# A change to a kernel

A Trainium2 kernel in raw Bass. Each change is traced through the code before it is run; then its result is given, and at the end why.

## The inputs

From the reference program:

~~~python
kernel_name = 'mk_perceiver_d1_seqx_r4_1c950a'
~~~

The reference program's inputs, by name, type and shape:

~~~text
x: float32 [64, 64, 256]
ctx_1024: float32 [64, 256, 256]
L0_xattn_Wq: float32 [256, 256]
L0_xattn_bq: float32 [256]
L0_xattn_Wkv: float32 [512, 256]
L0_xattn_bkv: float32 [512]
L0_xattn_q_gamma: float32 [16]
L0_xattn_q_beta: float32 [16]
L0_xattn_k_gamma: float32 [16]
L0_xattn_k_beta: float32 [16]
L0_xattn_Wproj: float32 [256, 256]
L0_xattn_bproj: float32 [256]
L0_attn_Wq: float32 [256, 256]
L0_attn_bq: float32 [256]
L0_attn_Wk: float32 [256, 256]
L0_attn_bk: float32 [256]
L0_attn_Wv: float32 [256, 256]
L0_attn_bv: float32 [256]
L0_attn_Wo: float32 [256, 256]
L0_attn_bo: float32 [256]
L0_attn_J_attn: float32 [16, 16, 16]
L0_attn_lambda_attn: float32 []
L0_ffn_router_w: float32 [256, 16]
L0_ffn_gate_w: float32 [16, 256, 128]
L0_ffn_up_w: float32 [16, 256, 128]
L0_ffn_down_w: float32 [16, 128, 256]
L0_ffn_shared_gate_w: float32 [256, 256]
L0_ffn_shared_up_w: float32 [256, 256]
L0_ffn_shared_down_w: float32 [256, 256]
~~~

## The kernel

This version passes the check below. Parts that the changes do not touch are left out, as marked.

~~~python
from contextlib import ExitStack
import numpy as np
import concourse.bass as bass
from concourse import mybir
ALU = mybir.AluOpType
ACT = mybir.ActivationFunctionType
AX = mybir.AxisListType
F32 = mybir.dt.float32
BF16 = mybir.dt.bfloat16
F32R = mybir.dt.float32r
I32 = mybir.dt.int32
U32 = mybir.dt.uint32
P = 128
DIM = 256
H, HD = 16, 16
B, N, M = 64, 64, 256
TOK = B * N
TILES = TOK // P
KD = DIM // P
HG = P // HD
G = H // HG
QG = 4
HP = H // 2
E, F = 16, 128
PAIRS = 2 * TOK
SLOTS = PAIRS // P + E
DEEP = 4
EPS = 1e-5
MASKED = -1e30
MAGIC = 1597463007.0
C_XT, C_Q = 1, 2
C_K, C_V = (0, 3), (4, 5)
C_USES, C_BANKS = 6, 2
A_QT, A_KT = 0, (1, 2)
A_MAX = 3
A_S = 11
A_OT = 19
A_USES, A_BANKS = 20, 2
B_XT, B_QK, B_V, B_QJ = 0, 1, 2, 3
B_S, B_PT, B_O = (4, 5), (6, 7), (8, 9)
B_WO, B_HT, B_GU, B_ST, B_Y = 10, 11, 12, 13, 14
B_USES, B_BANKS = 15, 3
class Event:
    def __init__(self, sem, k=1, per=1):
        self.sem, self.k, self.per = sem, k, per
    def of(self, tile):
        return tile * self.per + self.k
def freed(eng, event, tile, buffers=1):
    if not isinstance(tile, int) or tile >= buffers:
        eng.wait_ge(event.sem, tile * event.per + (event.k - buffers * event.per))
def ahead(eng, event, j, lag):
    if not isinstance(j, int) or j >= lag:
        eng.wait_ge(event.sem, event.of(j - lag))
def column(t, j):
    return t[:, j:j + 1] if isinstance(j, int) else t[:, bass.ds(j, 1)]
def row(t, j):
    return t[:, j, :] if isinstance(j, int) else t[:, bass.ds(j, 1), :].rearrange("p o m -> p (o m)")
def block_of(t, j):
    return t[j] if isinstance(j, int) else t[bass.ds(j, 1), :, :].rearrange("o p m -> p (o m)")
def perceiver_block(nc, w, out):
    x, ctxT = w["x"], w["ctxT"]
    with ExitStack() as ctx:
        def sb(name, shape, dt=F32):
            return ctx.enter_context(nc.sbuf_tensor(name, shape, dt))
        def sem(name):
            return ctx.enter_context(nc.semaphore(name))
# ... lines 67 to 70 left out
        wa = {n: sb("wa_" + n, [P, KD, DIM]) for n in "qkvo"}
        jmix = sb("jmix", [P, QG, P])
        w_route = sb("w_route", [P, KD, E])
        ws_gu = sb("ws_gu", [P, KD, 2 * DIM])
        ws_down = sb("ws_down", [P, KD, DIM])
        cols = sb("cols", [P, 15])
# ... lines 77 to 83 left out
        before = sb("before", [P, P])
# ... lines 85 to 125 left out
        x1T = sb("x1T", [P, KD, P])
# ... lines 127 to 178 left out
        rows_d = nc.dram_tensor("normalised_rows", (TOK, DIM), F32, kind="Internal").ap()
        base_d = nc.dram_tensor("rows_without_experts", (TOK, DIM), F32, kind="Internal").ap()
        y_d = nc.dram_tensor("expert_rows", (SLOTS * P, DIM), F32, kind="Internal").ap()
        ringC = ctx.enter_context(nc.psum_tensor("ringC", [P, C_BANKS, 512], F32))
        ringA = ctx.enter_context(nc.psum_tensor("ringA", [P, A_BANKS, 512], F32))
        oA = ctx.enter_context(nc.psum_tensor("oA", [P, 512], F32))
        ringB = ctx.enter_context(nc.psum_tensor("ringB", [P, B_BANKS, 512], F32))
        def bankA(u):
            return ringA[:, u % A_BANKS, :]
        def bankC(u):
            return ringC[:, u % C_BANKS, :]
        def bankB(u):
            return ringB[:, u % B_BANKS, :]
        def ring(name, banks, uses):
            full = [sem(f"full{name}{k}") for k in range(banks)]
            free = [sem(f"free{name}{k}") for k in range(banks)]
            return ([Event(full[u % banks], u // banks + 1, uses // banks) for u in range(uses)],
                    [Event(free[u % banks], u // banks + 1, uses // banks) for u in range(uses)])
        fullC, freeC = ring("C", C_BANKS, C_USES)
        fullA, freeA = ring("A", A_BANKS, A_USES)
        fullB, freeB = ring("B", B_BANKS, B_USES)
        def claim(pe, free, banks, u, tile):
            if u >= banks:
                pe.wait_ge(free[u - banks].sem, free[u - banks].of(tile))
            else:
                freed(pe, free[u + len(free) - banks], tile)
        def claimA(pe, u, tile):
            claim(pe, freeA, A_BANKS, u, tile)
        def claimC(pe, u, tile):
            claim(pe, freeC, C_BANKS, u, tile)
        def claimB(pe, u, tile):
            claim(pe, freeB, B_BANKS, u, tile)
        x1_ready, x2_ready, su_ready, qkT_ready = freeA[A_OT], freeB[B_WO], freeB[B_GU], freeB[B_QK]
# ... lines 212 to 227 left out
        out_done = [sem(f"out_done{c}") for c in range(DEEP)]
        ctx_in = [sem(f"ctx_in{k}") for k in range(KD)]
        def chain(name, *steps):
            one = sem(name)
            return {n: Event(one, k + 1, len(steps)) for k, n in enumerate(steps)}
        ev = {}
        for ln in "abc":
            ev.update(chain(f"{ln}_norm", f"{ln}_stats", f"{ln}_meanvar", f"{ln}_veps"))
            ev.update(chain(f"{ln}_rstd", f"{ln}_rstd"))
        ev.update(chain("newton", "s_eps", "s_shift", "newton_y0", *(f"newton_{s}" for n in range(3)
                        for s in (f"t{n}", f"u{n}", f"y{n + 1}"))))
        ev.update(chain("k_sq", "k_sq01", "k_sq23"))
        ev.update(chain("k_sum", "k_sum01", "k_sum23"))
        ev.update(chain("kn_ready", "kn01_ready", "kn23_ready"))
        ev.update(chain("qbdb_ready", "qbdb0_ready", "qbdb1_ready"))
        ev.update(chain("qbd_ready", "qbd0_ready", "qbd1_ready"))
        ev.update(chain("shift_ready", "shift0_ready", "shift1_ready"))
        ev.update(chain("pv", "pv0", "pv1", "pv2", "pv3"))
        ev.update(chain("heads_out", "rz0", "onlo0", "on0_ready", "rz1", "onlo1", "on1_ready"))
        ev.update(chain("z2", "z2_ready", "rz2_ready"))
        for n in ("ct_ready ct_rest_ready xn_ready xres_ready q_sq q_sum qn_ready x1n_ready x1b_ready q4_ready"
                  " oT_ready proj_full hT_ready route_full mx2_ready sh_ready ex_ready pn_ready h_ready th_ready sg_ready").split():
            ev.update(chain(n, n))
        for n in ("hot_ready hot_used ids_copied rows_turned rowsT_ready gu_ready eth_ready esg_ready esu_ready"
                  " esu_turned esuT_ready y_summed y_ready pos_copied half_summed res_ready").split():
            ev.update(chain(n, n))
        def bank(k):
            return ringC[:, k, :] if k < 2 else ringA[:, k - 2, :] if k < 4 else oA[:, :] if k == 4 else ringB[:, k - 5, :]
        block = ctx.enter_context(nc.Block())
        def rounds(eng, count, body, drain=0):
            for c in range(DEEP):
                body(c, c, 0)
            with eng.Fori(1, count // DEEP) as n:
                for c in range(DEEP):
                    body(n * DEEP + c, c, n)
            for c in range(drain):
                body(count + c, c, count // DEEP)
        def tiles(eng, step):
            for e in range(5):
                step(*(e - lag if e >= lag else None for lag in range(5)), (e - 1) % 2)
            with eng.Fori(2, TILES // 2 - 1) as n:
                for odd in range(2):
                    step(*(n * 2 + (odd + 1 - lag) for lag in range(5)), odd)
            for e in range(TILES - 1, TILES + 4):
                step(*(e - lag if e - lag < TILES else None for lag in range(5)), (e - 1) % 2)
# ... lines 273 to 275 left out
        def _(sp):
            def load(dst, src, done=weights_in):
                sp.dma_start(dst, src).then_inc(done, 16)
            def halves(name):
                return w[name].rearrange("(k p) n -> p k n", p=P)
            def load_cross_weights():
                load(cols[:, :], w["cols"])
                load(rows[:, :, :], w["rows"].partition_broadcast(P))
                load(wx_kv_in, halves("wx_kv"))
                load(wx_q[:, :, :], halves("wx_q"))
                load(wx_o[:, :, :], w["wx_o"])
                load(wa["o"][:, :, :], halves("wa_o"))
                load(ident[:, :], w["ident"])
                load(headmask[:, :], w["headmask"])
            def load_self_weights():
                for dst, name in ((wa["q"], "wa_q"), (wa["k"], "wa_k"), (wa["v"], "wa_v"), (w_route, "w_route"),
                                  (ws_down, "ws_down")):
                    load(dst[:, :, :], halves(name), self_weights_in)
                load(ws_gu[:, :, 0:DIM], halves("ws_gate"), self_weights_in)
                load(ws_gu[:, :, DIM:2 * DIM], halves("ws_up"), self_weights_in)
                load(jmix[:, :, :], w["jmix"], self_weights_in)
                load(quadmask[:, :], w["quadmask"], self_weights_in)
                load(causal[:, :], w["causal"], self_weights_in)
            def load_expert_weights():
                load(before[:, :], w["before"], expert_weights_in)
                load(numbers[:, :], w["numbers"].partition_broadcast(P), expert_weights_in)
                load(lane_no[:, :], w["lane_no"], expert_weights_in)
                load(w_down[:, :, :], w["e_down"].rearrange("e f d -> f e d"), expert_weights_in)
                for k in range(KD):
                    for half, name in enumerate(("e_gate", "e_up")):
                        load(w_gu[:, k, :, half * F:(half + 1) * F], w[name][:, k * P:(k + 1) * P, :].rearrange("e p f -> p e f"),
                             expert_weights_in)
            def load_tile(c):
                freed(sp, ev["ct_rest_ready"], c)
                for k in range(KD):
                    here = ctx_d[c, k] if isinstance(c, int) else \
                        ctx_d[bass.ds(c, 1), k, :, :, :].rearrange("o p b m -> p (o b) m")
                    sp.dma_start(ct_in[:, k, :, :], here).then_inc(ctx_in[k], 16)
                freed(sp, ev["xn_ready"], c)
                freed(sp, ev["xres_ready"], c)
                sp.dma_start(xt[:, :], block_of(x_d, c)).then_inc(x_in, 16)
            def step(e, c, a, b, d, s):
                if e is not None:
                    load_tile(e)
                if isinstance(e, int) and e == 0:
                    load_self_weights()
                if isinstance(e, int) and e == 2:
                    load_expert_weights()
                if d is not None:
                    sp.wait_ge(ev["h_ready"].sem, ev["h_ready"].of(d))
                    sp.dma_start(block_of(rows_t, d), h[:, :]).then_inc(h_out, 16)
                    sp.wait_ge(freeB[B_Y].sem, freeB[B_Y].of(d))
                    sp.dma_start(block_of(base_t, d), base[:, :]).then_inc(base_out, 16)
            rows_t = rows_d.rearrange("(t p) d -> t p d", p=P)
# ... lines 330 to 334 left out
            def store_y(j, c, n):
                sp.wait_ge(ev["y_ready"].sem, ev["y_ready"].of(j))
                sp.dma_start(block_of(y_t, j), y[:, c, :]).then_inc(y_out[c], 16)
            rounds(sp, SLOTS, store_y)
            def store_out(t, c, n):
                ahead(sp, ev["half_summed"], t, DEEP)
                sp.dma_start(base4[:, c, :], block_of(base_t, t)).then_inc(base_in[c], 16)
                if not isinstance(t, int) or t >= 2:
                    store_last(t - 2, (c - 2) % DEEP, n)
            def store_last(t, c, n):
                sp.wait_ge(ev["res_ready"].sem, ev["res_ready"].of(t))
                sp.dma_start(block_of(out_t, t), res[:, c, :]).then_inc(out_done[c], 16)
# ... lines 347 to 353 left out
        def _(pe):
# ... lines 355 to 360 left out
            def context_product(c, s, u, jj, part, halves=(0, 1)):
                if 0 in halves:
                    claimC(pe, u, c)
                if u == C_K[0] and 0 in halves:
                    pe.wait_ge(ev["ct_rest_ready"].sem, ev["ct_rest_ready"].of(c))
                for half in halves:
                    j = 2 * jj + half
# ... lines 368 to 373 left out
                if 1 in halves:
                    mm.then_inc(fullC[u].sem, 1)
            def turn(claim_, u, bank, full, src, tile):
                claim_(pe, u, tile)
                for k in range(KD):
                    mm = pe.transpose(bank(u)[:, k * P:(k + 1) * P], src[:, k * P:(k + 1) * P], ident[:, :])
                mm.then_inc(full[u].sem, 1)
            def project(claim_, u, bank, full, lhs, rhs, tile, n=DIM):
                claim_(pe, u, tile)
                for k in range(KD):
                    mm = pe.matmul(bank(u)[:, 0:n], lhs(k), rhs[:, k, 0:n], start=(k == 0), stop=(k == 1))
                mm.then_inc(full[u].sem, 1)
            def keys_turned(a, g):
                claimA(pe, A_KT[g], a)
                if g == 0:
                    pe.wait_ge(ev["kn23_ready"].sem, ev["kn23_ready"].of(a))
                for j in range(4):
                    mm = pe.transpose(bankA(A_KT[g])[:, j * P:(j + 1) * P], kn[:, j, g * P:(g + 1) * P], ident[:, :])
                mm.then_inc(fullA[A_KT[g]].sem, 1)
            def rough_scores(a, rounds_):
                for r in rounds_:
                    b, g, half = r // 4, r // 2 % 2, r % 2
                    u = A_MAX + r
                    claimA(pe, u, a)
                    if r == 0:
                        pe.wait_ge(freeA[A_KT[1]].sem, freeA[A_KT[1]].of(a))
                    if r in (0, 2):
                        pe.wait_ge(ev[f"qbdb{g}_ready"].sem, ev[f"qbdb{g}_ready"].of(a))
                    for c in range(2):
                        hh = 4 * half + 2 * c
                        mm = pe.matmul(bankA(u)[:, c * M:(c + 1) * M], qbdb[:, g, b, hh:hh + 2, :].rearrange("p a n -> p (a n)"),
                                       kTb[:, g, b * M:(b + 1) * M], start=True, stop=True)
                    mm.then_inc(fullA[u].sem, 1)
            def scores(a, r):
                b, g, mc = r // 4, r // 2 % 2, r % 2
                u = A_S + r
                claimA(pe, u, a)
                pe.matmul(bankA(u), kT[:, g, b * M + mc * P:b * M + (mc + 1) * P],
                          qbd[:, g, b, :, :].rearrange("p a n -> p (a n)"), start=True, stop=False)
                pe.wait_ge(ev[f"shift{b}_ready"].sem, ev[f"shift{b}_ready"].of(a))
                pe.matmul(bankA(u), negones[:, :], shift[:, b, 4 * g:4 * g + 4, :].rearrange("p a n -> p (a n)"),
                          start=False, stop=True).then_inc(fullA[u].sem, 1)
            def weighted(a, q):
                b, g = q // 2, q % 2
                pe.wait_ge(freeA[A_S + 2 * q + 1].sem, freeA[A_S + 2 * q + 1].of(a))
                if q == 0:
                    freed(pe, ev["on1_ready"], a)
                if q == 2:
                    pe.wait_ge(ev["on0_ready"].sem, ev["on0_ready"].of(a))
                for p4 in range(4):
                    hp = 4 * g + p4
                    for mc in range(2):
                        mm = pe.matmul(oA[:, hp * 34:hp * 34 + 33], pt[:, q % 2, mc, p4 * P:(p4 + 1) * P],
                                       va[:, 2 * b + mc, hp, 0:33], start=(mc == 0), stop=(mc == 1))
                mm.then_inc(ev[f"pv{q}"].sem, 1)
            def heads_turned(a):
                claimA(pe, A_OT, a)
                for b in range(2):
                    pe.wait_ge(ev[f"on{b}_ready"].sem, ev[f"on{b}_ready"].of(a))
                    mm = pe.transpose(bankA(A_OT)[:, b * P:(b + 1) * P], on[:, b, :, :].rearrange("p a d -> p (a d)"), ident[:, :])
                mm.then_inc(fullA[A_OT].sem, 1)
            def self_qk(b):
                if isinstance(b, int) and b == 0:
                    pe.wait_ge(self_weights_in, 16 * 10)
                claimB(pe, B_QK, b)
                pe.wait_ge(freeB[B_XT].sem, freeB[B_XT].of(b))
                for s, wt in enumerate((wa["q"], wa["k"])):
                    for g in range(G):
                        at = (s * G + g) * P
                        for k in range(KD):
                            mm = pe.matmul(bankB(B_QK)[:, at:at + P], wt[:, k, g * P:(g + 1) * P], x1T[:, k, :],
                                           start=(k == 0), stop=(k == 1))
                mm.then_inc(fullB[B_QK].sem, 1)
            def self_mix(b):
                if isinstance(b, int) and b == 0:
                    pe.wait_ge(self_weights_set, 1)
                claimB(pe, B_QJ, b)
                pe.wait_ge(ev["q4_ready"].sem, ev["q4_ready"].of(b))
                for q4 in range(QG):
                    mm = pe.matmul(bankB(B_QJ)[:, q4 * P:(q4 + 1) * P], jmix[:, q4, :], qk4[:, 0, q4, :], start=True, stop=True)
                mm.then_inc(fullB[B_QJ].sem, 1)
            def self_scores(b, g):
                claimB(pe, B_S[g], b)
                pe.wait_ge(bdt_ready.sem, bdt_ready.of(b))
                pe.wait_ge(qkT_ready.sem, qkT_ready.of(b))
                for p4 in range(4):
                    q4, j = 2 * g + p4 // 2, p4 % 2
                    for bb in range(2):
                        at = (p4 * 2 + bb) * N
                        mm = pe.matmul(bankB(B_S[g])[:, at:at + N],
                                       bd[:, q4, bb, 2 * j:2 * j + 2, :].rearrange("p a n -> p (a n)"),
                                       qk4[:, 1, q4, bb * N:(bb + 1) * N], start=True, stop=True)
                mm.then_inc(fullB[B_S[g]].sem, 1)
            def probs_turned(b, g):
                claimB(pe, B_PT[g], b)
                pe.wait_ge(ev["pn_ready"].sem, ev["pn_ready"].of(b))
                for p4 in range(4):
                    hp = 4 * g + p4
                    mm = pe.transpose(bankB(B_PT[g])[:, p4 * P:(p4 + 1) * P],
                                      pn[:, 2 * hp:2 * hp + 2, :].rearrange("p a n -> p (a n)"), ident[:, :])
                mm.then_inc(fullB[B_PT[g]].sem, 1)
            def self_weighted(b, bb):
                claimB(pe, B_O[bb], b)
                if bb == 0:
                    pe.wait_ge(freeB[B_V].sem, freeB[B_V].of(b))
                    pe.wait_ge(freeB[B_PT[1]].sem, freeB[B_PT[1]].of(b))
                pe.matmul(bankB(B_O[bb])[0:32, 0:HD], v2[:, 0, 0, :], v2[:, 0, 0, 0:HD], start=True, stop=True)
                lo = bb * N
                for g in range(G):
                    for odd in range(2):
                        for p4 in range(4):
                            hp = 4 * g + p4
                            mm = pe.matmul(bankB(B_O[bb])[32 * p4:32 * p4 + 32, g * N:(g + 1) * N],
                                           v2[lo:lo + N, hp, odd, :], pT[lo:lo + N, hp, odd * N:(odd + 1) * N],
                                           start=(odd == 0), stop=(odd == 1))
                mm.then_inc(fullB[B_O[bb]].sem, 1)
            def step(e, c, a, b, d, s):
                if c is not None:
                    context_product(c, s, C_K[0], 0, 0, (0,))
                if d is not None:
                    pe.wait_ge(su_ready.sem, su_ready.of(d))
                    turn(claimB, B_ST, bankB, fullB, su, d)
                if c is not None:
                    context_product(c, s, C_K[0], 0, 0, (1,))
                if d is not None:
                    pe.wait_ge(freeB[B_ST].sem, freeB[B_ST].of(d))
                    project(claimB, B_Y, bankB, fullB, lambda k: suT[:, k, :], ws_down, d)
                if b is not None:
                    pe.wait_ge(ev["x1n_ready"].sem, ev["x1n_ready"].of(b))
                    turn(claimB, B_XT, bankB, fullB, x1n, b)
                if a is not None:
                    rough_scores(a, (0, 1))
                if b is not None:
                    self_qk(b)
                if c is not None:
                    pe.wait_ge(ev["xn_ready"].sem, ev["xn_ready"].of(c))
                    turn(claimC, C_XT, bankC, fullC, xn, c)
                if a is not None:
                    rough_scores(a, (2, 3))
                if b is not None:
                    project(claimB, B_V, bankB, fullB, lambda k: x1T[:, k, :], wa["v"], b)
                if a is not None:
                    rough_scores(a, (4,))
                if c is not None:
                    pe.wait_ge(freeC[C_XT].sem, freeC[C_XT].of(c))
                    project(claimC, C_Q, bankC, fullC, lambda k: xnT[:, k, :], wx_q, c)
                if a is not None:
                    rough_scores(a, (5,))
                    rough_scores(a, (6, 7))
                if b is not None:
                    self_mix(b)
                if a is not None:
                    for r in range(4):
                        scores(a, r)
                    weighted(a, 0)
                if b is not None:
                    self_scores(b, 0)
                    self_scores(b, 1)
                if a is not None:
                    weighted(a, 1)
                    scores(a, 4)
                    scores(a, 5)
                if c is not None:
                    context_product(c, s, C_K[1], 1, 0)
                if a is not None:
# ... lines 539 to 564 left out
                if c is not None:
                    pe.wait_ge(ev["qn_ready"].sem, ev["qn_ready"].of(c))
                    turn(claimA, A_QT, bankA, fullA, qn, c)
                if b is not None:
# ... lines 569 to 590 left out
            def place(t, c, n):
                for k in range(2):
                    q = 2 * (c % 2) + k
                    if k == 0:
                        pe.wait_ge(ev["hot_ready"].sem, ev["hot_ready"].of(t))
                    mm = pe.matmul(bank(2)[:, 0:2 * SLOTS], at_slot[:, q, :], at_column[:, q, :], start=False, stop=False,
                                   skip_group_check=True)
                mm.then_inc(ev["hot_used"].sem, 1)
# ... lines 599 to 604 left out
                def now(lag):
                    i = j - lag
                    return not isinstance(i, int) or 0 <= i < SLOTS, i, (c - lag) % DEEP
# ... lines 608 to 641 left out
        def _(act):
            act.wait_ge(weights_set, 1)
            def values(c, jj):
                u = C_V[jj]
                act.wait_ge(fullC[u].sem, fullC[u].of(c))
                if jj == 0:
                    freed(act, ev["pv3"], c)
                act.activation(va[:, 2 * jj:2 * jj + 2, :, 0:32],
                               bankC(u).rearrange("p (j h d) -> p j h d", j=2, d=32), ACT.Copy).then_inc(freeC[u].sem, 1)
            def squares(c, jj):
                u = C_K[jj]
                act.wait_ge(freeC[u].sem, freeC[u].of(c))
                freed(act, ev[("k_sum01", "k_sum23")[jj]], c)
                act.activation(ksq[:, 2 * jj:2 * jj + 2, :], kc[:, 2 * jj:2 * jj + 2, :], ACT.Square)\
                    .then_inc(ev[("k_sq01", "k_sq23")[jj]].sem, 1)
            def exponential(a, r):
                act.wait_ge(fullA[A_S + r].sem, fullA[A_S + r].of(a))
                q = r // 2
                if r % 2 == 0:
                    if q >= 2:
                        act.wait_ge(ev[f"pv{q - 2}"].sem, ev[f"pv{q - 2}"].of(a))
                    else:
                        freed(act, ev[f"pv{q + 2}"], a)
                act.activation(pt[:, q % 2, r % 2, :], bankA(A_S + r), ACT.Exp).then_inc(freeA[A_S + r].sem, 1)
            def rows_of(dst, bank_, full, done, b):
                act.wait_ge(full.sem, full.of(b))
                act.copy(dst[:, :, :].rearrange("p k n -> p (k n)"), bank_[:, 0:DIM]).then_inc(done.sem, 1)
            def keys_in(c, g):
                act.wait_ge(fullA[A_KT[g]].sem, fullA[A_KT[g]].of(c))
                if g == 0:
                    freed(act, fullA[A_S + 7], c)
                act.activation(kT[:, g, :], bankA(A_KT[g]), ACT.Identity, bias=cols[:, 3:4], scale=cols[:, 2:3])
                act.activation(kTb[:, g, :], bankA(A_KT[g]), ACT.Identity, bias=cols[:, 3:4], scale=cols[:, 2:3])\
                    .then_inc(freeA[A_KT[g]].sem, 1)
            def queries_or_keys(b, side, done):
                act.wait_ge(fullB[B_QK].sem, fullB[B_QK].of(b))
                freed(act, fullB[B_S[1]], b)
                for q4 in range(QG):
                    g, lo = q4 // 2, q4 % 2 * (P // 2)
                    raw = bankB(B_QK)[lo:lo + P // 2, (side * G + g) * P:(side * G + g + 1) * P]
                    bias = cols[lo:lo + P // 2, 4 + 2 * side + g:5 + 2 * side + g]
                    quarter = cols[lo:lo + P // 2, 13 + g:14 + g]
                    act.activation(qk4[P // 2:P, side, q4, :], raw, ACT.Tanh, bias=bias)
                    ins = act.activation(qk4[0:P // 2, side, q4, :], raw, ACT.Identity,
                                         bias=bias if side else quarter, scale=1.0 if side else HD ** -0.5)
                ins.then_inc(done.sem, 1)
            def rough_queries(a, g):
                act.wait_ge(ev[f"qbd{g}_ready"].sem, ev[f"qbd{g}_ready"].of(a))
                act.copy(qbdb[:, g, :, :, :], qbd[:, g, :, :, :]).then_inc(ev[f"qbdb{g}_ready"].sem, 1)
            def step(e, c, a, b, d, s):
                if d is not None:
                    freed(act, fullB[B_Y], d)
                    rows_of(suT, bankB(B_ST), fullB[B_ST], freeB[B_ST], d)
                if b is not None:
                    freed(act, fullB[B_V], b)
                    rows_of(x1T, bankB(B_XT), fullB[B_XT], freeB[B_XT], b)
                if a is not None:
                    rough_queries(a, 1)
                if b is not None:
                    queries_or_keys(b, 0, ev["q4_ready"])
                if c is not None:
                    freed(act, fullC[C_Q], c)
                    rows_of(xnT, bankC(C_XT), fullC[C_XT], freeC[C_XT], c)
                if b is not None:
                    queries_or_keys(b, 1, qkT_ready)
                if c is not None:
                    squares(c, 0)
                if b is not None:
                    act.wait_ge(fullB[B_V].sem, fullB[B_V].of(b))
                    freed(act, fullB[B_O[1]], b)
                    vv = bankB(B_V)[:, 0:DIM].rearrange("p (h o d) -> p h o d", o=2, d=HD)
                    act.activation(v2[:, :, 0, 0:HD], vv[:, :, 0, :], ACT.Copy)
                    act.activation(v2[:, :, 1, HD:2 * HD], vv[:, :, 1, :], ACT.Copy).then_inc(freeB[B_V].sem, 1)
                if c is not None:
                    act.wait_ge(freeC[C_Q].sem, freeC[C_Q].of(c))
                    freed(act, ev["q_sum"], c)
                    act.activation(qsq[:, :], qc[:, :], ACT.Square).then_inc(ev["q_sq"].sem, 1)
                if a is not None:
                    for r in range(6):
# ... lines 721 to 730 left out
                if b is not None:
                    for g in range(G):
                        act.wait_ge(fullB[B_PT[g]].sem, fullB[B_PT[g]].of(b))
                        if g == 0:
                            freed(act, fullB[B_O[1]], b)
                        act.copy(pT[:, 4 * g:4 * g + 4, :].rearrange("p a n -> p (a n)"), bankB(B_PT[g])).then_inc(freeB[B_PT[g]].sem, 1)
                if b is not None:
                    freed(act, fullB[B_WO], b)
                    for bb in range(2):
                        act.wait_ge(fullB[B_O[bb]].sem, fullB[B_O[bb]].of(b))
                        act.activation(o2T[:, :, bb, :], bankB(B_O[bb])[:, 0:P].rearrange("p (g n) -> p g n", g=G), ACT.Copy)\
                            .then_inc(freeB[B_O[bb]].sem, 1)
                if c is not None:
                    values(c, 0)
# ... lines 745 to 752 left out
                if c is not None:
                    act.wait_ge(fullA[A_QT].sem, fullA[A_QT].of(c))
                    freed(act, ev["qbd1_ready"], c)
                    act.activation(qT[:, :, :].rearrange("p k n -> p (k n)"), bankA(A_QT)[:, 0:DIM], ACT.Identity,
                                   bias=cols[:, 1:2], scale=cols[:, 0:1]).then_inc(freeA[A_QT].sem, 1)
                if b is not None:
                    freed(act, fullB[B_GU], b)
                    rows_of(hT, bankB(B_HT), fullB[B_HT], ev["hT_ready"], b)
                if c is not None:
                    keys_in(c, 0)
                if b is not None:
                    act.wait_ge(fullB[B_GU].sem, fullB[B_GU].of(b))
                    freed(act, ev["sg_ready"], b)
                    act.activation(th[:, :], bankB(B_GU)[:, 0:DIM], ACT.Tanh, scale=0.5).then_inc(ev["th_ready"].sem, 1)
                if c is not None:
                    keys_in(c, 1)
                    rough_queries(c, 0)
            tiles(act, step)
            act.wait_ge(routed, 2)
            act.activation(prob, tmp, ACT.Exp).then_inc(exps_ready, 1)
            act.wait_ge(ids_ready, 1)
            def expert(j, c, n):
                def now(lag):
                    i = j - lag
                    return not isinstance(i, int) or 0 <= i < SLOTS, i, (c - lag) % DEEP
                go, i, s = now(0)
                if go:
                    act.wait_ge(ev["rows_turned"].sem, ev["rows_turned"].of(i))
                    ahead(act, ev["gu_ready"], i, 2)
# ... lines 782 to 794 left out
        def _(pool):
            pool.wait_ge(weights_set, 1)
            def step(e, c, a, b, d, s):
# ... lines 798 to 800 left out
                if b is not None:
                    freed(pool, x2_ready, b)
                    pool.tensor_tensor(x1b[:, :], x1[:, :], rows[:, 3, :], ALU.add).then_inc(ev["x1b_ready"].sem, 1)
                if c is not None:
                    freed(pool, x1_ready, c, buffers=2)
                    pool.tensor_tensor(xres[:, s, :], xt[:, :], rows[:, 2, :], ALU.add).then_inc(ev["xres_ready"].sem, 1)
                if a is not None:
                    for bb in range(2):
# ... lines 809 to 813 left out
                if e is not None:
                    pool.wait_ge(ev["ct_ready"].sem, ev["ct_ready"].of(e))
                    pool.tensor_tensor(ct_rest[:, 1 - s, :, :, :], ct_in[:, :, :, :], ct[:, 1 - s, :, :, :].bitcast(F32),
                                       ALU.subtract).then_inc(ev["ct_rest_ready"].sem, 1)
                if b is not None:
                    pool.wait_ge(ev["mx2_ready"].sem, ev["mx2_ready"].of(b))
# ... lines 820 to 843 left out
            def gather(j, c, n):
                if not (isinstance(n, int) and n == 0):
                    pool.wait_ge(rows_in[c], 16 * n)
                pool.tensor_copy(now_ids[:, c:c + 1], column(ids, j)).then_inc(ev["ids_copied"].sem, 1)
                pool.wait_ge(ev["ids_copied"].sem, ev["ids_copied"].of(j))
                ahead(pool, ev["rows_turned"], j, DEEP)
                pool.tensor_tensor(idle[:, :], lane_no[:, :], lane_no[:, :], ALU.add)
                pool.indirect_dma_start(out=xg[:, c, :], out_offset=None, in_=rows_d[:, :],
                                        in_offset=bass.IndirectOffsetOnAxis(ap=now_ids[:, c:c + 1], axis=0)).then_inc(rows_in[c], 16)
# ... lines 853 to 870 left out
        def _(dve):
# ... lines 872 to 876 left out
            dve.wait_ge(weights_in, 16 * 8)
            dve.tensor_copy(bcol, cols[:, 9:13].unsqueeze(2).to_broadcast([P, 4, P])).then_inc(setup_dve, 1)
            dve.tensor_reduce(wmean[:, :, 0:H], wx_q[:, :, :].rearrange("p k (h d) -> p k h d", d=HD), AX.X, ALU.add)
            dve.tensor_reduce(wmean[:, :, H:2 * H], wx_kv_in[:, :, 0:DIM].rearrange("p k (h d) -> p k h d", d=HD), AX.X, ALU.add)
# ... lines 881 to 899 left out
            def normalise(t, ln, src, dst, pre, done):
                dve.bn_stats(ln[:, 0:6], src[:, :]).then_inc(ev[pre + "_stats"].sem, 1)
                dve.wait_ge(ev[pre + "_stats"].sem, ev[pre + "_stats"].of(t))
                dve.memset(ln[:, 15:16], 0.0)
                dve.bn_aggr(ln[:, 6:8], ln[:, 0:6]).then_inc(ev[pre + "_meanvar"].sem, 1)
                dve.wait_ge(ev[pre + "_meanvar"].sem, ev[pre + "_meanvar"].of(t))
                dve.tensor_scalar(ln[:, 8:9], ln[:, 7:8], EPS, None, ALU.add).then_inc(ev[pre + "_veps"].sem, 1)
            def normalised(t, ln, src, dst, pre, done):
                dve.wait_ge(ev[pre + "_rstd"].sem, ev[pre + "_rstd"].of(t))
                dve.tensor_scalar(dst[:, :], src[:, :], ln[:, 6:7], ln[:, 9:10], ALU.subtract, ALU.mult).then_inc(ev[done].sem, 1)
            def keys(a, jj):
                u = C_K[jj]
                dve.wait_ge(fullC[u].sem, fullC[u].of(a))
                if jj == 0:
                    freed(dve, ev["kn23_ready"], a)
                dve.tensor_tensor(kc[:, 2 * jj:2 * jj + 2, :], bankC(u).rearrange("p (j n) -> p j n", j=2),
                                  rows[:, 1, :].unsqueeze(1).to_broadcast([P, 2, DIM]), ALU.add).then_inc(freeC[u].sem, 1)
            def sums(a, jj):
                dve.wait_ge(ev[("k_sq01", "k_sq23")[jj]].sem, ev[("k_sq01", "k_sq23")[jj]].of(a))
                dve.tensor_reduce(ss[:, H * (1 + 2 * jj):H * (3 + 2 * jj)],
                                  ksq[:, 2 * jj:2 * jj + 2, :].rearrange("p j (h d) -> p (j h) d", d=HD), AX.X, ALU.add)\
                    .then_inc(ev[("k_sum01", "k_sum23")[jj]].sem, 1)
# ... lines 922 to 940 left out
            def blocks(dst, src, mask):
                shape = [P, 2, mask.shape[1], N]
                return dict(out=dst, in0=src.unsqueeze(2).to_broadcast(shape),
                            in1=mask[:, :].unsqueeze(1).unsqueeze(3).to_broadcast(shape), op=ALU.mult)
            def query_blocks(c, g):
                dve.tensor_tensor(**blocks(qbd[:, g, :, :, :], qT[:, g, :].rearrange("p (b n) -> p b n", b=2), headmask))\
                    .then_inc(ev[f"qbd{g}_ready"].sem, 1)
            def maxima(a, rounds_):
                for r in rounds_:
                    bb, u = r // 4, A_MAX + r
                    dve.wait_ge(fullA[u].sem, fullA[u].of(a))
                    if r % 4 == 0:
                        freed(dve, ev[f"shift{bb}_ready"], a)
                    dve.tensor_reduce(mx[:, bb, 2 * (r % 4):2 * (r % 4) + 2], bankA(u).rearrange("p (c m) -> p c m", c=2),
                                      AX.X, ALU.max).then_inc(freeA[u].sem, 1)
            def heads_out(a, bb):
                oo = oA[:, 0:HP * 34].rearrange("p (a e) -> p a e", e=34)
                dve.wait_ge(ev[f"pv{2 * bb + 1}"].sem, ev[f"pv{2 * bb + 1}"].of(a))
                dve.reciprocal(rz[:, bb, :], oo[:, :, 32]).then_inc(ev[f"rz{bb}"].sem, 1)
                dve.wait_ge(ev[f"rz{bb}"].sem, ev[f"rz{bb}"].of(a))
                freed(dve, fullA[A_OT], a)
                for odd in range(2):
                    lo = odd * N
                    dve.tensor_tensor(on[lo:lo + N, bb, :, :], oo[lo:lo + N, :, odd * HD:(odd + 1) * HD],
                                      rz[lo:lo + N, bb, :].unsqueeze(2).to_broadcast([N, HP, HD]), ALU.mult)\
                        .then_inc(ev[(f"onlo{bb}", f"on{bb}_ready")[odd]].sem, 1)
            def step(e, c, a, b, d, s):
                if d is not None:
                    dve.wait_ge(fullB[B_Y].sem, fullB[B_Y].of(d))
                    if not isinstance(d, int) or d > 0:
                        dve.wait_ge(base_out, 16 * d)
                    dve.tensor_tensor(base[:, :], bankB(B_Y)[:, 0:DIM], x2[:, :], ALU.add).then_inc(freeB[B_Y].sem, 1)
                if c is not None:
                    dve.wait_ge(x_in, c * 16 + 16)
                    normalise(c, lnA, xt, xn, "a", "xn_ready")
                    keys(c, 0)
                    freed(dve, fullC[C_XT], c)
                    normalised(c, lnA, xt, xn, "a", "xn_ready")
                if a is not None:
                    maxima(a, (0, 1))
                    maxima(a, (2, 3, 4))
                if c is not None:
                    dve.wait_ge(fullC[C_Q].sem, fullC[C_Q].of(c))
                    dve.tensor_tensor(qc[:, :], bankC(C_Q)[:, 0:DIM], rows[:, 0, :], ALU.add).then_inc(freeC[C_Q].sem, 1)
                if a is not None:
                    maxima(a, (5, 6, 7))
                if b is not None:
                    if isinstance(b, int) and b == 0:
                        dve.wait_ge(self_weights_in, 16 * 10)
                        dve.tensor_scalar(jmix[P // 2:P, :, :], jmix[P // 2:P, :, :], cols[P // 2:P, 8:9], None, ALU.mult)
                        dve.tensor_scalar(ws_down[:, :, :], ws_down[:, :, :], 0.5, None, ALU.mult).then_inc(self_weights_set, 1)
                    dve.wait_ge(fullB[B_QJ].sem, fullB[B_QJ].of(b))
                    freed(dve, fullB[B_S[1]], b)
                    for q4 in range(QG):
                        ins = dve.tensor_tensor(**blocks(bd[:, q4, :, :, :], bankB(B_QJ)[:, q4 * P:(q4 + 1) * P]
                                                         .rearrange("p (b n) -> p b n", b=2), quadmask))
                    ins.then_inc(bdt_ready.sem, 1)
                if e is not None:
                    for k in range(KD):
                        dve.wait_ge(ctx_in[k], e * 16 + 16)
                    freed(dve, fullC[C_V[1]], e, buffers=2)
                    dve.tensor_copy(ct[:, 1 - s, :, :, :], ct_in[:, :, :, :]).then_inc(ev["ct_ready"].sem, 1)
                if c is not None:
                    dve.wait_ge(ev["q_sq"].sem, ev["q_sq"].of(c))
                    dve.tensor_reduce(ss[:, 0:H], qsq[:, :].rearrange("p (h d) -> p h d", d=HD), AX.X, ALU.add).then_inc(ev["q_sum"].sem, 1)
                if b is not None:
                    for g in range(G):
                        dve.wait_ge(fullB[B_S[g]].sem, fullB[B_S[g]].of(b))
                        if g == 0:
                            freed(dve, ev["sh_ready"], b)
                        dve.scalar_tensor_tensor(sc[:, 8 * g:8 * g + 8, :], bankB(B_S[g]).rearrange("p (a n) -> p a n", n=N), 1.0,
                                                 causal[:, :].unsqueeze(1).to_broadcast([P, 8, N]), ALU.mult, ALU.add)\
                            .then_inc(freeB[B_S[g]].sem, 1)
                    for g in range(G):
                        dve.wait_ge(freeB[B_S[g]].sem, freeB[B_S[g]].of(b))
                    dve.tensor_reduce(mx2[:, :], sc[:, :, :], AX.X, ALU.max).then_inc(ev["mx2_ready"].sem, 1)
                if a is not None:
# ... lines 1018 to 1028 left out
                if c is not None:
# ... lines 1030 to 1032 left out
                    dve.tensor_tensor(qn[:, :].rearrange("p (h d) -> p h d", d=HD), qc[:, :].rearrange("p (h d) -> p h d", d=HD),
                                      rr[:, 0:H].unsqueeze(2).to_broadcast([P, H, HD]), ALU.mult).then_inc(ev["qn_ready"].sem, 1)
                if a is not None:
                    heads_out(a, 1)
                if b is not None:
                    dve.wait_ge(fullB[B_WO].sem, fullB[B_WO].of(b))
                    dve.wait_ge(ev["x1b_ready"].sem, ev["x1b_ready"].of(b))
                    freed(dve, freeB[B_Y], b)
                    dve.tensor_tensor(x2[:, :], bankB(B_WO)[:, 0:DIM], x1b[:, :], ALU.add).then_inc(x2_ready.sem, 1)
                    dve.wait_ge(x2_ready.sem, x2_ready.of(b))
                    normalise(b, lnC, x2, h, "c", "h_ready")
# ... lines 1044 to 1048 left out
                if a is not None:
                    dve.wait_ge(ev["proj_full"].sem, ev["proj_full"].of(a))
                    dve.wait_ge(ev["xres_ready"].sem, ev["xres_ready"].of(a))
                    freed(dve, ev["x1b_ready"], a)
                    freed(dve, ev["x1n_ready"], a)
# ... lines 1054 to 1059 left out
                if b is not None:
                    dve.wait_ge(ev["route_full"].sem, ev["route_full"].of(b))
                    dve.tensor_copy(row(logits, b), bankB(B_HT)[:, DIM:DIM + E]).then_inc(freeB[B_HT].sem, 1)
                if c is not None:
                    dve.wait_ge(freeA[A_QT].sem, freeA[A_QT].of(c))
# ... lines 1065 to 1067 left out
                if b is not None:
                    dve.wait_ge(ev["th_ready"].sem, ev["th_ready"].of(b))
                    dve.scalar_tensor_tensor(sg[:, :], th[:, :], 1.0, bankB(B_GU)[:, 0:DIM], ALU.add, ALU.mult).then_inc(ev["sg_ready"].sem, 1)
                    dve.wait_ge(ev["sg_ready"].sem, ev["sg_ready"].of(b))
                    freed(dve, fullB[B_ST], b)
                    dve.tensor_tensor(su[:, :], sg[:, :], bankB(B_GU)[:, DIM:2 * DIM], ALU.mult).then_inc(su_ready.sem, 1)
                if c is not None:
                    query_blocks(c, 1)
# ... lines 1076 to 1079 left out
            def link(ins):
                steps[0] += 1
                ins.then_inc(routed, 1)
                dve.wait_ge(routed, steps[0])
            def te(v):
                return v.rearrange("p (t e) -> p t e", e=E)
            def by_tile(v):
                return v.unsqueeze(2).to_broadcast([P, TILES, E])
# ... lines 1088 to 1145 left out
            def hots(t, c, n):
                if not isinstance(t, int) or t >= 2:
                    dve.wait_ge(ev["hot_used"].sem, ev["hot_used"].of(t - 2))
                for k in range(2):
                    q = 2 * (c % 2) + k
                    dve.tensor_scalar(at_slot[:, q, :], lane, column(in_tile[:, k, :], t), None, ALU.is_equal)
                    dve.tensor_scalar(at_column[:, q, 0:SLOTS], slot_tile, column(of_tile[:, k, :], t), lane_no[:, :],
                                      ALU.is_equal, ALU.mult)
                    ins = dve.tensor_scalar(at_column[:, q, SLOTS:2 * SLOTS], slot_tile, column(of_tile[:, k, :], t),
                                            column(tile_no, t), ALU.is_equal, ALU.mult)
                ins.then_inc(ev["hot_ready"].sem, 1)
# ... lines 1157 to 1162 left out
                def now(lag):
                    i = j - lag
                    return not isinstance(i, int) or 0 <= i < SLOTS, i, (c - lag) % DEEP
# ... lines 1166 to 1182 left out
            def combine(t, c, n):
                dve.wait_ge(base_in[c], 16 * n + 16)
                dve.wait_ge(yg_in[c], 32 * n + 32)
                if not (isinstance(n, int) and n == 0):
                    dve.wait_ge(out_done[c], 16 * n)
                dve.scalar_tensor_tensor(res[:, c, :], yg[:, c, 0, :], column(coef[:, 0, :], t), base4[:, c, :], ALU.mult, ALU.add)\
                    .then_inc(ev["half_summed"].sem, 1)
                dve.wait_ge(ev["half_summed"].sem, ev["half_summed"].of(t))
                dve.scalar_tensor_tensor(res[:, c, :], yg[:, c, 1, :], column(coef[:, 1, :], t), res[:, c, :], ALU.mult, ALU.add)\
                    .then_inc(ev["res_ready"].sem, 1)
            rounds(dve, TILES, combine)
def laid_out(a):
    def t(m):
        return np.ascontiguousarray(m.T)
    def col(v):
        return v.reshape(-1, P).T
    def per_head(v):
        return np.tile(v, HG).reshape(P, 1)
# ... lines 1201 to 1203 left out
    jmix = np.zeros((QG, 2, H // QG, HD, 2, H // QG, HD), f32)
# ... lines 1205 to 1208 left out
    d = {
# ... lines 1210 to 1216 left out
        "cols": np.ascontiguousarray(np.concatenate(
            [per_head(a["L0_xattn_q_gamma"]), per_head(a["L0_xattn_q_beta"]),
             per_head(a["L0_xattn_k_gamma"]), per_head(a["L0_xattn_k_beta"]),
             col(a["L0_attn_bq"]), col(a["L0_attn_bk"]), np.tile(a["L0_attn_lambda_attn"].reshape(1, 1), (P, 1)),
# ... lines 1221 to 1230 left out
        "causal": np.tile(np.where(q[None] > q[:, None], MASKED, 0).astype(f32), (2, 1)),
    }
    return {n: np.ascontiguousarray(v) for n, v in d.items()}
def kernel(**inputs):
    import numpy as _np
    import concourse.bacc as _bacc
    from concourse import mybir as _mybir
    from concourse.bass_utils import run_bass_kernel_spmd as _run
    nc = _bacc.Bacc("TRN2", target_bir_lowering=False, num_devices=1)
    arrays = laid_out({n: _np.asarray(a) for n, a in inputs.items()})
    aps = {n: nc.dram_tensor(f"in_{n}", a.shape, _mybir.dt.from_np(a.dtype), kind="ExternalInput").ap() for n, a in arrays.items()}
    out = nc.dram_tensor("out", (TOK, DIM), F32, kind="ExternalOutput").ap()
    perceiver_block(nc, aps, out)
    r = _run(nc, [{f"in_{n}": a for n, a in arrays.items()}], core_ids=[0])
    return r.results[0]["out"].reshape(B, N, DIM)
~~~

## The check

Each version is built for the chip and then run in the instruction-level simulator with its race detector on. The run must end, and the outputs must be finite and agree with the reference within bounds. A version can fail by a data race, a semaphore race, a deadlock, NaN or inf, wrong values, a read of memory that it has not written, or a refusal by the build. The simulator fills memory that was never written with NaN and refuses most reads of bytes that still belong to an earlier tile.

## Change 1, to the kernel above

~~~diff
--- before.py
+++ after.py
@@ -245,7 +245,7 @@
         ev.update(chain("pv", "pv0", "pv1", "pv2", "pv3"))
         ev.update(chain("heads_out", "rz0", "onlo0", "on0_ready", "rz1", "onlo1", "on1_ready"))
         ev.update(chain("z2", "z2_ready", "rz2_ready"))
-        for n in ("ct_ready ct_rest_ready xn_ready xres_ready q_sq q_sum qn_ready x1n_ready x1b_ready q4_ready"
+        for n in ("q_full ct_ready ct_rest_ready xn_ready xres_ready q_sq q_sum qn_ready x1n_ready x1b_ready q4_ready"
                   " oT_ready proj_full hT_ready route_full mx2_ready sh_ready ex_ready pn_ready h_ready th_ready sg_ready").split():
             ev.update(chain(n, n))
         for n in ("hot_ready hot_used ids_copied rows_turned rowsT_ready gu_ready eth_ready esg_ready esu_ready"
@@ -432,18 +432,18 @@
                     pe.wait_ge(ev[f"on{b}_ready"].sem, ev[f"on{b}_ready"].of(a))
                     mm = pe.transpose(bankA(A_OT)[:, b * P:(b + 1) * P], on[:, b, :, :].rearrange("p a d -> p (a d)"), ident[:, :])
                 mm.then_inc(fullA[A_OT].sem, 1)
-            def self_qk(b):
-                if isinstance(b, int) and b == 0:
-                    pe.wait_ge(self_weights_in, 16 * 10)
-                claimB(pe, B_QK, b)
-                pe.wait_ge(freeB[B_XT].sem, freeB[B_XT].of(b))
-                for s, wt in enumerate((wa["q"], wa["k"])):
-                    for g in range(G):
-                        at = (s * G + g) * P
-                        for k in range(KD):
-                            mm = pe.matmul(bankB(B_QK)[:, at:at + P], wt[:, k, g * P:(g + 1) * P], x1T[:, k, :],
-                                           start=(k == 0), stop=(k == 1))
-                mm.then_inc(fullB[B_QK].sem, 1)
+            def self_qk(b, side):
+                if side == 0:
+                    if isinstance(b, int) and b == 0:
+                        pe.wait_ge(self_weights_in, 16 * 10)
+                    claimB(pe, B_QK, b)
+                    pe.wait_ge(freeB[B_XT].sem, freeB[B_XT].of(b))
+                for g in range(G):
+                    at = (side * G + g) * P
+                    for k in range(KD):
+                        mm = pe.matmul(bankB(B_QK)[:, at:at + P], wa["qk"[side]][:, k, g * P:(g + 1) * P], x1T[:, k, :],
+                                       start=(k == 0), stop=(k == 1))
+                mm.then_inc((ev["q_full"], fullB[B_QK])[side].sem, 1)
             def self_mix(b):
                 if isinstance(b, int) and b == 0:
                     pe.wait_ge(self_weights_set, 1)
@@ -501,28 +501,32 @@
                 if b is not None:
                     pe.wait_ge(ev["x1n_ready"].sem, ev["x1n_ready"].of(b))
                     turn(claimB, B_XT, bankB, fullB, x1n, b)
-                if a is not None:
-                    rough_scores(a, (0, 1))
-                if b is not None:
-                    self_qk(b)
+                if b is not None:
+                    self_qk(b, 0)
+                if a is not None:
+                    rough_scores(a, (0,))
+                if b is not None:
+                    self_qk(b, 1)
+                if a is not None:
+                    rough_scores(a, (1,))
                 if c is not None:
                     pe.wait_ge(ev["xn_ready"].sem, ev["xn_ready"].of(c))
                     turn(claimC, C_XT, bankC, fullC, xn, c)
                 if a is not None:
-                    rough_scores(a, (2, 3))
+                    rough_scores(a, (2,))
                 if b is not None:
                     project(claimB, B_V, bankB, fullB, lambda k: x1T[:, k, :], wa["v"], b)
                 if a is not None:
-                    rough_scores(a, (4,))
+                    rough_scores(a, (3, 4,))
                 if c is not None:
                     pe.wait_ge(freeC[C_XT].sem, freeC[C_XT].of(c))
                     project(claimC, C_Q, bankC, fullC, lambda k: xnT[:, k, :], wx_q, c)
                 if a is not None:
-                    rough_scores(a, (5,))
-                    rough_scores(a, (6, 7))
+                    rough_scores(a, (5, 6,))
                 if b is not None:
                     self_mix(b)
                 if a is not None:
+                    rough_scores(a, (7,))
                     for r in range(4):
                         scores(a, r)
                     weighted(a, 0)
@@ -674,7 +678,8 @@
                 act.activation(kTb[:, g, :], bankA(A_KT[g]), ACT.Identity, bias=cols[:, 3:4], scale=cols[:, 2:3])\
                     .then_inc(freeA[A_KT[g]].sem, 1)
             def queries_or_keys(b, side, done):
-                act.wait_ge(fullB[B_QK].sem, fullB[B_QK].of(b))
+                full = (ev["q_full"], fullB[B_QK])[side]
+                act.wait_ge(full.sem, full.of(b))
                 freed(act, fullB[B_S[1]], b)
                 for q4 in range(QG):
                     g, lo = q4 // 2, q4 % 2 * (P // 2)
@@ -696,6 +701,7 @@
                     freed(act, fullB[B_V], b)
                     rows_of(x1T, bankB(B_XT), fullB[B_XT], freeB[B_XT], b)
                 if a is not None:
+                    rough_queries(a, 0)
                     rough_queries(a, 1)
                 if b is not None:
                     queries_or_keys(b, 0, ev["q4_ready"])
@@ -766,7 +772,6 @@
                     act.activation(th[:, :], bankB(B_GU)[:, 0:DIM], ACT.Tanh, scale=0.5).then_inc(ev["th_ready"].sem, 1)
                 if c is not None:
                     keys_in(c, 1)
-                    rough_queries(c, 0)
             tiles(act, step)
             act.wait_ge(routed, 2)
             act.activation(prob, tmp, ACT.Exp).then_inc(exps_ready, 1)
~~~

### Trace

1. Hunks in order.
   - (i) The event list gains `q_full`, one semaphore with per = 1.
   - (ii) `self_qk(b)` becomes `self_qk(b, side)`. Side 0 writes columns 0:256 of bank B_QK and increments `q_full`. Side 1 writes columns 256:512 and increments `fullB[B_QK]`.
   - (iii) The PE `step` is reordered: self_qk 0, rough 0, self_qk 1, rough 1, C_XT, rough 2, B_V, rough 3 and 4, C_Q, rough 5 and 6, `self_mix`, rough 7, scores.
   - (iv) `queries_or_keys` waits for `q_full` on side 0 and `fullB[B_QK]` on side 1.
   - (v) ACT gains `rough_queries(a, 0)` before `rough_queries(a, 1)`.
   - (vi) ACT loses `rough_queries(c, 0)` at the end of the step.

2. Hunk (i), the name. `chain("q_full", "q_full")` gives Event(sem, 1, 1), so `of(b)` = b + 1. PE increments once per b, through `(ev["q_full"], fullB[B_QK])[side]`. No other printed line uses the name, so the count matches.

3. Hunk (ii), the waits. The old function waited for `self_weights_in`, `claimB(pe, B_QK, b)` and `freeB[B_XT]`. All three stay, under `side == 0`. Side 1 follows on the same engine, so the weights and x1T are still there. x1T is rewritten only after `freed(act, fullB[B_V], b)`, and B_V is issued after side 1. `wa["qk"[side]]` gives wa["q"] or wa["k"], the same operands at the same columns `(side * G + g) * P`. Each region's `start=(k == 0)` group closes before the next opens, so the numbers are unchanged.

4. Hunks (ii) and (iv), the bank. After `q_full`, ACT may read `bankB(B_QK)[lo:lo + P // 2, 0:256]`. PE may at that moment write columns 256:512 of the same bank with side 1. Does anything order them? PE between the sides runs `rough_scores(a, (0,))`, which waits for `qbdb0_ready`. ACT raises that before its Q reads, so it puts neither access before the other. ACT between has only `rough_queries(a, 1)` and the wait on `q_full`. The Trainium skill's PSUM page says a TensorE write and a ScalarE read of one bank and quadrant at the same time collide, even at disjoint columns. This ordering hole is real. Whether the accesses overlap on a given run depends on timing: `rough_queries(a, 1)` may well outlast the four K matmuls.

5. Hunks (v) and (vi), the moved copy. The write of qbdb[:, 0] for tile a now happens one step later, before PE's r = 0, whose wait on `qbdb0_ready` still names tile a. Could it wait in a circle? ACT's preceding work is `rows_of(x1T, ...)`, which needs `fullB[B_XT]`, issued by PE before r = 0. `qbd0_ready.of(a)` was raised by DVE in the previous step. So the copy can proceed. The next writer of qbd[:, 0] is the DVE code for c, whose lines 1065 to 1067 are left out, apart from the printed wait on `freeA[A_QT].of(c)`. That event comes from ACT's qT activation, issued later on ACT than `rough_queries(a, 0)`. ACT's FIFO and that increment therefore keep the read ahead of the overwrite.

6. Hunk (iii), the bank A claims. Use u = 3 + r, and each claim waits for freeA[u - 2].
   - r = 1 (u = 4) needs `freeA[2]`, already waited for at r = 0.
   - r = 2 (u = 5) needs maxima 0; r = 3 and 4 need maxima 1 and 2.
   - DVE reaches `maxima(a, (0, 1))` and `(2, 3, 4)` before its wait on `fullC[C_Q]`, so r = 3 and 4 ahead of C_Q cause no cycle.
   - C_XT on PE needs `xn_ready`, which DVE raises before the maxima.
   - r = 5 and 6 (u = 8, 9) need maxima 3 and 4, also before DVE's C_Q wait.

7. Hunk (iii), rough 7 moved below `self_mix`. What does `self_mix` wait for? `if isinstance(b, int) and b == 0: pe.wait_ge(self_weights_set, 1)`, then `claimB` and `q4_ready`. The printed increment of `self_weights_set` is on DVE, on the `ws_down` scaling, inside `if b is not None: if ... b == 0`. In the DVE step that block stands directly after `maxima(a, (5, 6, 7))`. That loop waits for `fullA[A_MAX + r]` for r = 5, 6, 7.

8. By hand, the trip with b = 0. In `tiles`, the lags give e = 3, c = 2, a = 1, b = 0, d = None, all Python ints, so the b == 0 branches are emitted and a is not None.
   - PE issues r = 5 and 6 for tile 1, then `self_mix(0)` and blocks at `self_weights_set >= 1`.
   - DVE runs maxima 5 and 6, then waits for `fullA[10].of(1)`. Use 10 is on bank 0 with k = 10 // 2 + 1 = 6 and per = 20 // 2 = 10, so the target is 16.
   - Bank 0's full count: tile 0 gave 10; in tile 1, uses 0, 2, 4, 6, 8 give 5 more, total 15. The sixteenth comes from use 10, that is r = 7, which PE issues after `self_mix(0)`.
   - Can another increment supply it? Later bank 0 uses, such as scores or A_QT of tile 2, come later in PE's own stream. None is ahead of the blocked wait.

9. Is the cycle closed? PE waits for DVE's `self_weights_set`; DVE waits for PE's r = 7. A wait holds back everything behind it in that engine's stream, so DVE cannot skip to the scaling. In the old order `rough_scores(a, (6, 7))` preceded `self_mix`, so DVE got past maxima 7 and reached the scaling. The weight loads on SP are not part of it. For b > 0 the wait on `self_weights_set` is absent, but the kernel never gets there. This stop does not depend on timing.

10. Remaining places. `q4_ready` for `self_mix(0)` comes from ACT's side 0, which needs only `q_full` and does not save the cycle. The scores still start after r = 7, on their own `freeA` claims.

11. Two faults are found. The B_QK bank is read by ACT while K matmuls may write it, an unordered pair that precedes the stop in program order but needs overlap, or a detector that tracks whole banks. The circular wait at e = 3 between `self_mix(0)` and `maxima(1, ...)` at r = 7 happens on every schedule. The forecast is a deadlock in the first step that has b = 0, with a reported bank race as the chief alternative.

Verdict before the run: it deadlocks (chance of passing: 3 in 100).

### Result

The version failed with a data race.

~~~text
PsumBankConflict: PSUM bank conflict (core 0): Activation READ(ringB) and the earlier PE WRITE(ringB) both use PSUM bank 6, partitions 0-31, and nothing orders them: the earlier instruction is PE instruction #220 and engine Activation is only synchronized with PE instructions through #214.
Prior Instruction I-632 :  PE Matmult out=[dt.float32@ringB_set+896:[[1536, 128], [1, 128]]] in=[dt.float32@x1T_set+128:[[256, 128], [1, 128]], dt.float32@wa_k_set+384:[[512, 128], [1, 128]]] start_tensor_calc=False stop_tensor_calc=True tile_size=(128, 128) tile_position=(0, 0)  update:S[fullB1]++1
Current Instruction I-3294 : ACT Activation wait:S[q_full]>=1 out=[dt.float32@qk4_set+65536:[[1024, 64], [1, 128]]] in=[dt.float32@ringB_set+512:[[1536, 64], [1, 128]], dt.float32@cols_set+4:[[15, 64], [1, 1]], 1, 0] func=ActivationFunctionType.Tanh 
~~~

## Trying a fix

Step 4 found it: PE #220, ending side 1 at ringB+896, precedes ACT's Tanh read at +512, which waits only for `q_full`. The K matmuls must await `q4_ready`, keeping the early Q start. Step 9's circle also stands; scaling before maxima 5 opens it.

~~~diff
--- before.py
+++ after.py
@@ -439,4 +439,6 @@
                     claimB(pe, B_QK, b)
                     pe.wait_ge(freeB[B_XT].sem, freeB[B_XT].of(b))
+                else:
+                    pe.wait_ge(ev["q4_ready"].sem, ev["q4_ready"].of(b))
                 for g in range(G):
                     at = (side * G + g) * P
@@ -988,11 +990,11 @@
                     dve.wait_ge(fullC[C_Q].sem, fullC[C_Q].of(c))
                     dve.tensor_tensor(qc[:, :], bankC(C_Q)[:, 0:DIM], rows[:, 0, :], ALU.add).then_inc(freeC[C_Q].sem, 1)
+                if isinstance(b, int) and b == 0:
+                    dve.wait_ge(self_weights_in, 16 * 10)
+                    dve.tensor_scalar(jmix[P // 2:P, :, :], jmix[P // 2:P, :, :], cols[P // 2:P, 8:9], None, ALU.mult)
+                    dve.tensor_scalar(ws_down[:, :, :], ws_down[:, :, :], 0.5, None, ALU.mult).then_inc(self_weights_set, 1)
                 if a is not None:
                     maxima(a, (5, 6, 7))
                 if b is not None:
-                    if isinstance(b, int) and b == 0:
-                        dve.wait_ge(self_weights_in, 16 * 10)
-                        dve.tensor_scalar(jmix[P // 2:P, :, :], jmix[P // 2:P, :, :], cols[P // 2:P, 8:9], None, ALU.mult)
-                        dve.tensor_scalar(ws_down[:, :, :], ws_down[:, :, :], 0.5, None, ALU.mult).then_inc(self_weights_set, 1)
                     dve.wait_ge(fullB[B_QJ].sem, fullB[B_QJ].of(b))
                     freed(dve, fullB[B_S[1]], b)
~~~

PE now writes K only after ACT's last Q read, and ACT reaches that read with no need of side 1, so the new wait closes no circle. DVE scales the self weights from loads SP issued at e = 0, so `self_mix(0)` can pass and r = 7 follows. The residual risk is an order resting on left-out DVE lines, such as the reuse of qbd[:, 0] after the moved copy. A pass is expected. Chance of passing: 87 in 100.

The patched version passed the check.

The run confirms that the two hunks together pass the check; neither was run alone, so the deadlock and its cure by the DVE move are recounted only, and the patched version was not run on a chip. The patch cures the bank fault. It keeps the split and the early Q start, but gives up overlapping ACT's Q reads with the K matmuls. The `q4_ready` wait in `self_mix` is now redundant.

## Why change 1 failed

The rule that decides the case is that two engines' accesses to one PSUM bank and 32-partition quadrant need an order even at disjoint columns; it is on the Trainium skill's PSUM page. Before the change, ACT waited for `fullB[B_QK]`, which PE raised only after all the Q and K matmuls.

On a chip, overlap would raise `PSUM_COLLISION`, with reads mostly wrong, per that page; whether it overlaps there is not run.

The trace in hindsight. Step 2 says that no other printed line uses the name `q_full`, but ACT's `queries_or_keys` waits on it; no other printed line increments it, so the count stands. Step 4 found the cause. Step 11 ranked it lower, because it "needs overlap, or a detector that tracks whole banks". The message names one bank and quadrant and says that nothing orders the two accesses, so no overlap was needed. The forecast and verdict of a deadlock did not hold: the run ended on the race.

The order of events was also in the code. In the trip with b = 0, PE issues both sides of `self_qk` before `self_mix(0)`, and ACT's Q read waits on nothing inside the cycle: `freed(act, fullB[B_S[1]], b)` emits no wait at b = 0. The bank pair can therefore be met before the stop. Step 4's "has only" leaves out that `freed` call; for b > 0 it waits for the previous tile's scores, which does not order the two accesses.

The cycle of steps 7 to 9 recounts correctly: `fullA[10].of(1)` is 16, and bank 0 has 15. No run showed it, since the race ended the first one. The patched version does not have it: the `self_weights_set` increment now stands ahead of `maxima(a, (5, 6, 7))` on DVE.

To carry over. When one PSUM bank's completion signal is split so that a reader starts on the first half, check whether the second half's matmuls still write that bank in the quadrants being read, with nothing to order them against the reader. When forecasting this check, rank an unordered pair by where its accesses are issued, not by whether they are likely to overlap.
